# A change to a kernel

A Trainium2 kernel in raw Bass. Each change is traced through the code before it is run; then its result is given, and at the end why.

## The inputs

From the reference program:

~~~python
kernel_name = 'mk_decoder_postln_d1_seqx_r4_8b5b1a'
~~~

The reference program's inputs, by name, type and shape:

~~~text
x: float32 [16, 256, 256]
ctx_768: float32 [16, 256, 192]
L0_attn_mu_k: float32 [256]
L0_attn_mu_v: float32 [256]
L0_attn_mu_r: float32 [256]
L0_attn_Wk: float32 [256, 256]
L0_attn_Wv: float32 [256, 256]
L0_attn_Wr: float32 [256, 256]
L0_attn_W_out: float32 [256, 256]
L0_attn_w: float32 [256]
L0_attn_u: float32 [256]
L0_xattn_Wq: float32 [256, 256]
L0_xattn_bq: float32 [256]
L0_xattn_Wk: float32 [192, 256]
L0_xattn_bk: float32 [256]
L0_xattn_Wv: float32 [192, 256]
L0_xattn_bv: float32 [256]
L0_xattn_Wo: float32 [256, 256]
L0_xattn_bo: float32 [256]
L0_ffn_w_gate: float32 [16, 256]
L0_ffn_w1_e: float32 [16, 128, 256]
L0_ffn_w3_e: float32 [16, 128, 256]
L0_ffn_w2_e: float32 [16, 256, 128]
L0_ffn_w1_s: float32 [256, 256]
L0_ffn_w3_s: float32 [256, 256]
L0_ffn_w2_s: float32 [256, 256]
~~~

## The kernel

This version passes the check below. Parts that the changes do not touch are left out, as marked.

~~~python
from contextlib import ExitStack
import numpy as np
import concourse.bass as bass
from concourse import mybir
F32 = mybir.dt.float32
F32R = mybir.dt.float32r
ACT = mybir.ActivationFunctionType
ALU = mybir.AluOpType
AX = mybir.AxisListType
P = 128
L, TOK, D = 16, 256, 256
CKV = 192
CP = CKV // 2
NT = TOK // P
ND = D // P
HEADS, HD = 16, 16
HG = P // HD
E, F = 16, 128
GROUPS, TOPG, TOPK = 4, 2, 4
# ... lines 20 to 25 left out
QUAD = 4
RING = 6
PAIRS = L * HEADS // 2
class Event:
    def __init__(self, sem, per):
        self.sem, self.per = sem, per
    def at(self, l, k=None):
        return l * self.per + (self.per if k is None else k)
# ... lines 34 to 38 left out
        self.k, self.first, self.steps, self.pair = k, first, steps, pair
        self.last = first + steps - 1
        self.blocks = NT * TOPK * steps + E
        self.pairs = self.blocks // 2
        self.cap = steps * TOK + P
        self.fill = steps * NT + 1
        self.dump = E * self.cap
EPOCHS = [Epoch(0, 0, 9, 0), Epoch(1, 9, 6, 44)]
DENSE = L - 1
ROUTED = sum(e.pairs for e in EPOCHS)
UNITS = ROUTED + E
EPOCH_OF = [e for e in EPOCHS for _ in range(e.steps)]
PAIR_EPOCH = [e for e in EPOCHS for _ in range(e.pairs)]
PLANS = {e.last + 2: e for e in EPOCHS}
PLAN_PARTS = [0, 3, 8, PLANNED]
def slot_of(s, g):
# ... lines 55 to 79 stand in the diff
            return ctx.enter_context(nc.sbuf_tensor(name, shape, dt))
        def bank(name):
            return ctx.enter_context(nc.psum_tensor(name, [P, 512], F32))
        def sem(name):
            return ctx.enter_context(nc.semaphore(name))
        def event(name, per=1):
            return Event(sem(name), per)
        Wp = sb("Wp", [P, 5, ND, D])
        WK, WV, WR, WOUT, WQ = range(5)
        Wo = sb("Wo", [P, ND, D])
# ... lines 90 to 100 left out
        numb = sb("numb", [P, 2 * E])
# ... lines 102 to 117 left out
        x1b = sb("x1b", [P, 2, NT, D])
# ... lines 119 to 125 left out
        PT = sb("PT", [P, RING, NT, TOK])
# ... lines 127 to 130 left out
        pair = sb("pair", [P, NT * GROUPS, 6])
        gsum = sb("gsum", [P, NT, GROUPS])
        ggt = sb("ggt", [P, NT, GROUPS, GROUPS])
        geq = sb("geq", [P, NT, GROUPS, GROUPS])
        grank = sb("grank", [P, NT * GROUPS])
# ... lines 136 to 154 stand in the diff
        comb = sb("comb", [P, NT, E])
        st = sb("st", [P, 7, NT, 6])
# ... lines 157 to 169 stand in the diff
        bend = sb("bend", [P, E])
        bshift = sb("bshift", [P, E + 1])
        bhot = sb("bhot", [P, E + 1])
        bof = sb("bof", [P, 1])
        bcol = sb("bcol", [P, 2])
        fetch_of = sb("fetch_of", [1, 2 * ROUTED], mybir.dt.int32)
# ... lines 176 to 182 stand in the diff
            return b[:, :].rearrange("p (n c) -> p n c", n=n)
        cut = bS[:, :, :].rearrange("p m (t k) -> p m t k", t=NT)
# ... lines 185 to 190 left out
        s_zero = sem("s_zero")
# ... lines 192 to 198 left out
        s_wo = sem("s_wo")
        s_base = sem("s_base")
        s_bv = sem("s_bv")
        s_again = [sem(f"s_again{n}") for n in range(BASES)]
# ... lines 203 to 205 left out
        s_out = [sem(f"s_out{n}") for n in range(BASES)]
        s_sent = [sem("s_sent0"), sem("s_sent1")]
        s_pad = sem("s_pad")
        s_fill = sem("s_fill")
        s_last = sem("s_last")
        s_xb = [sem(f"s_xb{n}") for n in range(XBUFS)]
        s_yb = [sem(f"s_yb{n}") for n in range(4)]
        s_yg = [sem(f"s_yg{n}") for n in range(AHEAD)]
# ... lines 214 to 254 left out
        d_z2 = event("d_z2")
        d_x2 = event("d_x2")
# ... lines 257 to 262 left out
        d_slots = event("d_slots")
# ... lines 264 to 268 left out
        d_acc = event("d_acc")
# ... lines 270 to 272 left out
        p_cnt = event("p_cnt")
# ... lines 274 to 285 stand in the diff
        d_t2 = event("d_t2")
# ... lines 287 to 289 left out
        p_slot = event("p_slot")
        a_y = event("a_y")
        d_sum = event("d_sum", TOPK)
# ... lines 293 to 295 left out
        d_last = event("d_last")
        block = ctx.enter_context(nc.Block())
        STEPS = range(-2, L)
        TAILS = range(TAIL, END)
        def gu_bank(i):
            return bT if i >= FIRST and i % 2 else bY
        def x_bank(i):
            return bM if i > FIRST and i % 2 else bC
        def late(i):
            return i + 1 >= FIRST
        def hid(i):
            return Sc[:, 0, 0, i % 2].rearrange("p (b f) -> p b f", b=2) if i >= FIRST else hidb[:, :, :]
# ... lines 308 to 314 stand in the diff
            return p_slot.at(k - FIRST)
        @block.sync
        def _(sp):
# ... lines 318 to 343 left out
            sp.dma_start(Wo[:, :, :], wo.rearrange("(j p) d -> p j d", p=P)).then_inc(s_wo, 16)
            load_turned(1)
            for n, w in enumerate((w1, w3)):
# ... lines 347 to 364 stand in the diff
                    sp.wait_ge(d_rows.sem, d_rows.at(e.k))
                    for p in range(2):
                        sp.wait_ge(s_sent[p], 16 * NT * TOPK * ((e.last + 2 - p) // 2))
# ... lines 368 to 385 stand in the diff
                sp.wait_ge(s_base, 16 * (l + 1))
                sp.dma_start(acc[:, l % BASES], Base[l]).then_inc(s_again[l % BASES], 16)
            def store(l):
                sp.wait_ge(d_norm.sem, d_norm.at(l))
                sp.dma_start(out[l].rearrange("(t p) d -> p t d", p=P), acc[:, l % BASES]).then_inc(s_out[l % BASES], 16)
            def slot(s, g):
                a, b, t, u = s + 1, s + 2, s - 1, slot_of(s, g)
                i = u - START
                if s in PLANS and g == 1:
                    pad(PLANS[s])
                if 0 <= s < E // 2 and g in (1, 6):
                    fill(2 * s + g // 6)
                if 0 <= a < L and 0 <= b < L and g == 4:
                    if s + 3 < L:
                        load_turned(s + 3)
# ... lines 401 to 408 stand in the diff
                if 0 <= i < ROUTED:
                    fetch(i + XBUFS)
                if 0 <= t < L and g == 7:
                    sp.wait_ge(d_acc.sem, d_acc.at(t))
                    sp.dma_start(Base[t], stg[:, :, :]).then_inc(s_base, 16)
# ... lines 414 to 425 stand in the diff
                    load_base(BASE_AT[u])
            for s in STEPS:
                for g in range(8):
# ... lines 429 to 440 stand in the diff
        @block.tensor
        def _(pe):
# ... lines 443 to 477 left out
            def context_v(s):
                if s >= 2:
                    pe.wait_ge(d_slots.sem, d_slots.at(s - 2))
                if s + 1 < L:
                    pe.wait_ge(a_thr.sem, a_thr.at(s + 1))
                if s in PLANS:
                    pe.wait_ge(d_plan.sem, d_plan.at(PLANS[s].k, 1))
# ... lines 485 to 622 left out
            def values(q):
                s, i, m = q // 4, q % 4 // 2, q % 2
                pe.wait_ge(a_pt.sem, a_pt.at(QUAD * q + QUAD - 1))
                if q % 4 == 0:
                    pe.wait_ge(a_v.sem, a_v.at(s))
                    if s:
                        pe.wait_ge(a_o.sem, a_o.at(s - 1))
                for k in range(NT):
                    for c in range(QUAD):
                        v = Vs[:, k, QUAD * i + c].rearrange("p b f -> p (b f)")[:, m * HD:m * HD + HB]
                        last = mm(cols(bO)[HB * c:HB * (c + 1), i, :], v, PT[:, (QUAD * q + c) % RING, k, :],
                                  start=(m == 0 and k == 0), stop=(m == 1 and k == NT - 1))
                last.then_inc(p_av.sem, 1)
# ... lines 636 to 717 left out
            def slot(s, g):
                n, a, b, t = 8 * s + g, s + 1, s + 2, s - 1
                i = slot_of(s, g) - START
                heads, A, B, T = 0 <= n < PAIRS, 0 <= a < L, 0 <= b < L, 0 <= t < L
# ... lines 722 to 782 left out
            def tail(u):
                i = u - START
                if i == FIRST:
                    turn_rows(i + 1)
                if i < UNITS:
                    last = gate_up(i, weights.get(i))
                load_weights(i + 1, 0)
                if i + 2 < ROUTED:
                    last = turn_rows(i + 2)
                if late(i - 2) and i - 2 < UNITS:
                    last = turn_hidden(i - 2)
                if late(i - 4):
                    last = down(i - 4, weights.pop(i - 4, None))
                last.then_inc(p_slot.sem, 1)
                load_weights(i + 1, 1)
                if u == TAIL:
                    values(PAIRS // 2 - 1)
                if u in LAST_T:
                    t_chunk(DENSE, LAST_T[u])
                if u == LAST_COUNT:
                    count(EPOCHS[1])
                if u == LAST_TURN:
                    turn_plan(EPOCHS[1])
# ... lines 806 to 812 left out
        def _(act):
            fn = act.activation
            M = bM[:, :]
            def flat(t):
                return t.rearrange("p a b -> p (a b)")
# ... lines 818 to 840 left out
            def copy_v(s):
# ... lines 842 to 844 left out
                for t in range(NT):
                    v = M[:, t * D:(t + 1) * D].rearrange("p (i c m f) -> p i c m f", i=ND, m=2, c=QUAD)
                    put = Vs[:, t].rearrange("p (i c) b f -> p i c b f", c=QUAD)
# ... lines 848 to 850 left out
            def copy_x1(s):
                act.wait_ge(p_x1T.sem, p_x1T.at(s))
                fn(flat(x1T), M, ACT.Copy).then_inc(a_x1T.sem, 1)
# ... lines 854 to 868 left out
            def copy_probs(n, m):
# ... lines 870 to 873 left out
                fn(flat(PT[:, h % RING]), bT[:, :], ACT.Copy).then_inc(a_pt.sem, 1)
            def copy_out(s):
# ... lines 876 to 878 left out
                fn(flat(ao[:, :, :]), bO[:, :], ACT.Copy).then_inc(a_o.sem, 1)
            def t_chunk(s, n):
                if n == 0:
                    act.wait_ge(p_rT.sem, p_rT.at(s))
                    fn(rT[:, :], bU[0:HEADS, 0:TOK], ACT.Copy).then_inc(a_rT.sem, 1)
                elif n == 3:
                    act.wait_ge(p_x2T.sem, p_x2T.at(s))
                    fn(flat(x2T[:, :, :]), bU[:, :], ACT.Copy).then_inc(a_x2T.sem, 1)
                elif n == 4:
                    act.wait_ge(p_gate.sem, p_gate.at(s))
                    fn(gth[:, :], bU[:, 0:NT * E], ACT.Tanh, scale=0.5).then_inc(a_gate.sem, 1)
                elif n in (5, 6):
                    c = n - 5
# ... lines 892 to 899 stand in the diff
                    act.wait_ge(p_slot.sem, slot_done(max(i - 2, FIRST)))
                else:
                    act.wait_ge(p_xb.sem, p_xb.at(i))
                    if i >= 2:
                        act.wait_ge(p_gu.sem, p_gu.at(i - 2))
# ... lines 905 to 910 stand in the diff
                else:
# ... lines 912 to 914 left out
                fn(tgb[:, :, :], cols(gu_bank(i))[:, :, 0:F], ACT.Tanh, scale=0.5).then_inc(a_tg.sem, 1)
            def copy_hidden(i):
                if late(i):
                    act.wait_ge(p_slot.sem, slot_done(i + 2))
# ... lines 919 to 924 left out
                fn(turned(i), (bS[:, 0] if late(i) else bC)[:, 0:2 * P].rearrange("p (b t) -> p b t", b=2), ACT.Copy).then_inc(a_h.sem, 1)
            def copy_y(i):
                if late(i):
                    act.wait_ge(p_slot.sem, slot_done(i + 4))
# ... lines 929 to 939 stand in the diff
                i = slot_of(s, g) - START
                heads, A, B, T = 0 <= n < PAIRS, 0 <= a < L, 0 <= b < L, 0 <= t < L
                if 0 <= i < ROUTED:
# ... lines 943 to 980 left out
            def tail(u):
                i = u - START
                if i == FIRST:
                    copy_rows(i)
                else:
                    if i == FIRST + 1:
                        copy_rows(i)
                    if i + 1 < ROUTED:
                        copy_rows(i + 1)
                    if late(i - 3) and i - 3 < UNITS:
                        copy_hidden(i - 3)
                    if late(i - 5) and i - 5 < ROUTED:
                        copy_y(i - 5)
                    if i - 1 < UNITS:
                        tanh_gate(i - 1)
                if u == TAIL:
                    copy_out(DENSE)
                if u in LAST_T:
                    t_chunk(DENSE, LAST_T[u])
# ... lines 1000 to 1005 left out
        def _(dve):
            stt, tt, ts = dve.scalar_tensor_tensor, dve.tensor_tensor, dve.tensor_scalar
            M = cols(bM)
            def flat(t):
                return t.rearrange("p a b -> p (a b)")
            def moments(n, s, src):
                for t in range(NT):
                    last = dve.bn_stats(st[:, n, t, :], src[:, t, :])
                last.then_inc(d_st[n].sem, 1)
                dve.wait_ge(s_zero, 1)
                dve.wait_ge(d_st[n].sem, d_st[n].at(s))
                for t in range(NT):
                    last = dve.bn_aggr(mv[:, n, t, :], st[:, n, t, :])
                last.then_inc(d_mv[n].sem, 1)
                dve.wait_ge(d_mv[n].sem, d_mv[n].at(s))
                ts(vpe[:, n, :], mv[:, n, :, 1], EPS, None, ALU.add).then_inc(d_vpe[n].sem, 1)
            def norm(n, s, src, dst, done):
                dve.wait_ge(g_rstd[n].sem, g_rstd[n].at(s))
# ... lines 1024 to 1029 stand in the diff
            dve.memset(mhalf[:, :], -0.5)
            dve.memset(ones[:, :], 1.0)
            dve.memset(taken[:, 0, :], 0.0)
            dve.memset(Vs[:, :, :, :, :].rearrange("p t g b f -> p (t g) b f")[:, :, 1, :], 0.0).then_inc(s_zero, 1)
            dve.wait_ge(s_vec, 16)
            dve.wait_ge(s_const, 16 * 4)
            dve.tensor_reduce(heads_of[:, :], idn[:, :].rearrange("p (h d) -> p h d", d=HD), AX.X, ALU.add).then_inc(s_mask, 1)
            dve.wait_ge(s_mask, 1)
            dve.tensor_reduce(mask[:, :], heads_of[:, :].rearrange("p (c m) -> p m c", m=2), AX.X, ALU.add).then_inc(s_mask, 1)
            dve.wait_ge(s_mask, 2)
            ts(mask[:, :], mask[:, :], SCALE, None, ALU.mult).then_inc(s_mask, 1)
# ... lines 1041 to 1052 left out
            def fold_bv():
                dve.wait_ge(p_bv.sem, 1)
                dve.tensor_copy(Sc[:, 1, 1, 0], bU[:, 0:D]).then_inc(d_bo.sem, 1)
                dve.wait_ge(p_bv.sem, 2)
                tt(bo_row[:, :], bo_row[:, :], bU[:, D:2 * D], ALU.add).then_inc(d_bo.sem, 1)
            def weigh_k(s):
# ... lines 1059 to 1062 left out
                tt(ekv, ek, M, ALU.mult).then_inc(d_ekv.sem, 1)
# ... lines 1064 to 1067 left out
            def finish_wkv(s):
                dve.wait_ge(a_thr.sem, a_thr.at(s))
                stt(flat(num), flat(thr), 1.0, flat(num), ALU.add, ALU.mult).then_inc(d_num.sem, 1)
# ... lines 1071 to 1073 left out
                tt(num, num, den, ALU.mult).then_inc(d_wkv.sem, 1)
            def add_x(s):
                dve.wait_ge(p_wout.sem, p_wout.at(s))
                dve.wait_ge(s_x, 16 * (s + 1))
                stt(x1[:, :, :], M, 0.5, x1[:, :, :], ALU.mult, ALU.add).then_inc(d_z1.sem, 1)
                dve.wait_ge(d_z1.sem, d_z1.at(s))
                moments(0, s, x1)
            def clip(n):
# ... lines 1082 to 1086 left out
                ts(Sc[:, n % 3].rearrange("p m t k -> p (m t k)"), flat(bS[:, :, :]), CLAMP, -CLAMP, ALU.min, ALU.max).then_inc(d_clip.sem, 1)
                dve.wait_ge(d_clip.sem, d_clip.at(n))
                dve.tensor_reduce(flat(nmx[:, n % 3]), Sc[:, n % 3].rearrange("p m t k -> p (m t) k"), AX.X, ALU.max, negate=True).then_inc(d_max.sem, 1)
            def t_chunk(s, n):
# ... lines 1091 to 1093 left out
                elif n == 1:
                    dve.wait_ge(p_R.sem, p_R.at(s))
                    dve.wait_ge(a_o.sem, a_o.at(s))
                    tt(ao[:, :, :], ao[:, :, :], cols(bU), ALU.mult).then_inc(d_ao.sem, 1)
                elif n == 2:
                    dve.wait_ge(p_wo.sem, p_wo.at(s))
                    dve.wait_ge(g_x1b.sem, g_x1b.at(s))
# ... lines 1101 to 1107 stand in the diff
                    step[0] += 1
                    ins.then_inc(d_route.sem, 1)
                    return step[0]
                def after(k):
                    dve.wait_ge(d_route.sem, d_route.at(s, k))
# ... lines 1113 to 1127 left out
                elif part == 1:
# ... lines 1129 to 1132 left out
                    off = grank[:, :].rearrange("p (g a) -> p g a", a=1).to_broadcast([P, NT * GROUPS, EG])
                    after(did(tt(m4, v, off, ALU.add)))
                    for t in range(NT):
                        last = dve.max(top[:, t, :], msk[:, t, :])
                    after(did(last))
                    for t in range(NT):
# ... lines 1139 to 1149 stand in the diff
                    did(dve.reciprocal(wrec[:, :], wrec[:, :]))
                elif s == DENSE:
                    after(step[0])
                    by = top[:, :, 0:TOPK].rearrange("p t (k a) -> p t k a", a=1).to_broadcast([P, NT, TOPK, E])
                    after(did(tt(place[:, :, :, :], hot[:, :, :, :], by, ALU.mult)))
                    after(did(dve.tensor_reduce(comb[:, :, :], place[:, :, :, :].rearrange("p t k e -> p t e k"), AX.X, ALU.add)))
                    by = wrec[:, :].rearrange("p (t a) -> p t a", a=1).to_broadcast([P, NT, E])
                    tt(comb[:, :, :], comb[:, :, :], by, ALU.mult).then_inc(d_comb.sem, 1)
                else:
# ... lines 1159 to 1162 left out
                    wt = wrec[:, :].rearrange("p (t a) -> p t a", a=1).to_broadcast([P, NT, TOPK])
                    tt(wtok[:, s, :].rearrange("p (t k) -> p t k", k=TOPK), top[:, :, 0:TOPK], wt, ALU.mult)
                    dve.wait_ge(p_pos.sem, p_pos.at(s))
                    for t in range(NT):
                        at = bM[:, t * E:(t + 1) * E].rearrange("p (a e) -> p a e", a=1).to_broadcast([P, TOPK, E])
# ... lines 1168 to 1177 stand in the diff
                h = stg[:, c, :]
                stt(h, h, 1.0, bU[:, 0:TOK], ALU.add, ALU.mult).then_inc(d_sh1.sem, 1)
                dve.wait_ge(d_sh1.sem, d_sh1.at(s, c + 1))
# ... lines 1181 to 1187 stand in the diff
                stt(tgb[:, :, :], tgb[:, :, :], 1.0, g[:, :, 0:F], ALU.add, ALU.mult).then_inc(d_t1.sem, 1)
                dve.wait_ge(d_t1.sem, d_t1.at(i))
                if i == FIRST:
                    dve.wait_ge(p_t.sem, p_t.at(2 * PAIRS - 1))
                elif i > FIRST:
                    dve.wait_ge(p_slot.sem, slot_done(i))
                elif i:
                    dve.wait_ge(p_h.sem, p_h.at(i - 1))
                if i < ROUTED:
                    tt(hid(i), tgb[:, :, :], g[:, :, F:2 * F], ALU.mult).then_inc(d_t2.sem, 1)
# ... lines 1198 to 1204 left out
            def sum_dense():
                dve.wait_ge(p_slot.sem, slot_done(UNITS + 3))
                dve.wait_ge(d_acc.sem, d_acc.at(DENSE))
# ... lines 1208 to 1212 left out
            def plan(e, part):
                step = [PLAN_PARTS[part]]
                def did(ins):
                    step[0] += 1
                    ins.then_inc(d_plan.sem, 1)
                def after():
                    dve.wait_ge(d_plan.sem, d_plan.at(e.k, step[0]))
                def row(t, n):
# ... lines 1221 to 1223 left out
                if part == 0:
# ... lines 1225 to 1228 left out
                    if e.k == 0:
                        stt(pad_of[:, :], numb[:, 0:E], float(e.cap), got, ALU.mult, ALU.add).then_inc(d_pads.sem, 1)
# ... lines 1231 to 1248 left out
                else:
# ... lines 1250 to 1261 left out
                    did(ts(bcol[:, 1:2], bcol[:, 1:2], float(2 * 2 * F), None, ALU.add))
                    ts(bcol[:, 0:1], bcol[:, 0:1], float(e.dump), None, ALU.min).then_inc(d_cols.sem, 1)
                assert step[0] == PLAN_PARTS[part + 1]
            def tables(e):
                dve.wait_ge(p_cols.sem, p_cols.at(e.k))
# ... lines 1267 to 1305 stand in the diff
                        dve.wait_ge(d_sum.sem, d_sum.at(j, k))
                    stt(total[:, t, :], yg[:, j % AHEAD, k, :], wtok[:, l, q:q + 1], total[:, t, :], ALU.mult, ALU.add).then_inc(d_sum.sem, 1)
                if t:
                    dve.wait_ge(d_sum.sem, d_sum.at(j))
# ... lines 1310 to 1317 stand in the diff
            def slot(s, g):
                n, a, b, t, u = 8 * s + g, s + 1, s + 2, s - 1, slot_of(s, g)
                i = u - START
                A, B, T = 0 <= a < L, 0 <= b < L, 0 <= t < L
# ... lines 1322 to 1329 left out
                if s in PLANS and g == 0:
                    for part in range(3):
                        plan(PLANS[s], part)
                if T and g == 1:
                    t_chunk(t, 1)
                if A and g == 1:
                    finish_wkv(a)
# ... lines 1337 to 1354 stand in the diff
                    weigh_k(b)
                if T and g == 7:
                    shared_hidden(t, 1)
                if 0 <= i < ROUTED:
# ... lines 1359 to 1366 left out
            def tail(u):
                i = u - START
                if u == TAIL:
                    t_chunk(DENSE, 0)
                if FIRST < i <= UNITS:
                    hidden(i - 1)
                if u in LAST_T and LAST_T[u] in (1, 2):
# ... lines 1374 to 1390 stand in the diff
                    shared_sum(DENSE)
                if u == SUMMED:
                    sum_dense()
                if u in HALF_AT:
                    combine(HALF_AT[u])
            for s in STEPS:
                for g in range(8):
                    slot(s, g)
# ... lines 1399 to 1405 stand in the diff
            def rsqrt(n, s):
                pool.wait_ge(d_vpe[n].sem, d_vpe[n].at(s))
                pool.tensor_tensor(rstd[:, n, :], vpe[:, n, :], mhalf[:, :], ALU.pow).then_inc(g_rstd[n].sem, 1)
            def final_rsqrt(l):
                rsqrt(2 + l % 4, l // 4)
            def mixes(s):
# ... lines 1412 to 1417 left out
                for m in range(3):
# ... lines 1419 to 1421 left out
                    pool.tensor_tensor(mix[:, m], dx, mu, ALU.mult).then_inc(g_dmix.sem, 1)
                    pool.wait_ge(g_dmix.sem, g_dmix.at(s, m + 1))
                    pool.tensor_tensor(mix[:, m], mix[:, m], before, ALU.add).then_inc(g_mix.sem, 1)
            def sums(s):
# ... lines 1426 to 1428 left out
                pool.tensor_tensor(den, ek, by, ALU.mult).then_inc(g_den.sem, 1)
                pool.tensor_tensor(num, ekv, by, ALU.mult).then_inc(g_den.sem, 1)
# ... lines 1431 to 1435 left out
                pool.tensor_tensor(Sd, Sd, by, ALU.mult).then_inc(g_state.sem, 1)
                pool.tensor_tensor(Sn, Sn, by, ALU.mult).then_inc(g_state.sem, 1)
# ... lines 1438 to 1440 left out
            def send(s, part):
                if not 0 <= s < DENSE:
                    return
                if s == EPOCHS[1].first and part == 0:
                    pool.wait_ge(s_fill, 16 * E)
# ... lines 1446 to 1454 stand in the diff
                pool.wait_ge(d_x1.sem, d_x1.at(s))
                if s >= 2:
                    pool.wait_ge(d_z2.sem, d_z2.at(s - 2))
# ... lines 1458 to 1507 stand in the diff
    a = {k: np.asarray(v) for k, v in inputs.items()}
    at, xa, ff = "L0_attn_", "L0_xattn_", "L0_ffn_"
# ... lines 1510 to 1539 left out
        args.append(nc.dram_tensor(name, v.shape, mybir.dt.from_np(v.dtype), kind="ExternalInput").ap())
# ... lines 1541 to 1543 left out
~~~

## The check

Each version is built for the chip and then run in the instruction-level simulator with its race detector on. The run must end, and the outputs must be finite and agree with the reference within bounds. A version can fail by a data race, a semaphore race, a deadlock, NaN or inf, wrong values, a read of memory that it has not written, or a refusal by the build. The simulator fills memory that was never written with NaN and refuses most reads of bytes that still belong to an earlier tile. The race detector takes semaphore waits and drains, with what follows from them, as order. Queue order serves between TensorE's matmuls and transposes, except in the row-tile case below; on another engine it does not order a compute instruction's write after an earlier compute instruction's read, whatever the distance. It also counts as data races, when nothing orders them, two engines on one PSUM bank and 32-partition quadrant, reads included; two matmuls from different row tiles of one tiling mode into one bank and quadrant; and two Pool instructions in which different Q7 cores both read or both write the same 16 partitions, the cores being counted from each operand's start partition. A wait on an engine's compute instruction covers its earlier compute instructions. Most reads of SBUF or PSUM bytes last written under another tensor's name are refused, padding included.

## Change 1, to the kernel above

~~~diff
--- before.py
+++ after.py
@@ -55,25 +55,30 @@
     return 8 * (s + 2) + g
 START = slot_of(11, 6)
 TAIL = slot_of(L, 0)
-AHEAD, LATE, BASES, XBUFS = 4, 3, 5, 3
+AHEAD, LATE, BASES, XBUFS, IDS = 3, 1, 5, 3, 12
+ROW = D + 16
+SPARE = DENSE * TOK * TOPK
 LAST_T = {TAIL: 0, TAIL + 1: 1, TAIL + 2: 2, TAIL + 4: 3, TAIL + 5: 4, TAIL + 9: 5, TAIL + 10: 6, TAIL + 11: 8}
 LAST_NORM = TAIL + 3
 LAST_ROUTER = {TAIL + 6: 0, TAIL + 7: 1, TAIL + 8: 2}
 LAST_COUNT, LAST_TURN, LAST_TABLES = TAIL + 1, TAIL + 5, TAIL + 6
 LAST_PLAN = {TAIL + 2: 0, TAIL + 3: 1, TAIL + 4: 2}
-LAST_LOCATE = {TAIL + 7: 0, TAIL + 8: 1}
 FIRST = TAIL - START
-COMBINED = [START + EPOCHS[0].pairs + 7 + 17 * j // 10 for j in range(NT * DENSE)]
+LOADED = [START + EPOCHS[0].pairs + 6 + 3 * j // 2 for j in range(NT * EPOCHS[0].steps)]
+LOADED += [START + ROUTED + 6 + j for j in range(NT * EPOCHS[1].steps)]
+LOAD_AT = {u: j for j, u in enumerate(LOADED)}
+COMBINED = [u + 1 for u in LOADED]
 HALF_AT = {u: j for j, u in enumerate(COMBINED)}
-STORE_AT = {COMBINED[NT * l] + 2: l - LATE for l in range(LATE, DENSE)}
+RSQRT_AT = {COMBINED[NT * l + 1]: l for l in range(DENSE)}
+STORE_AT = {COMBINED[NT * l] + 1: l - LATE for l in range(LATE, DENSE)}
 BASE_AT = {TAIL + 6 + l: l for l in range(BASES)}
-BASE_AT.update({COMBINED[NT * (l - 2)] + 4: l for l in range(BASES, DENSE)})
+BASE_AT.update({COMBINED[NT * (l - 2)] + 1: l for l in range(BASES, DENSE)})
 SUMMED = START + UNITS + 4
 END = max(COMBINED[-1], SUMMED) + 1
 VECS = ["mu_k", "mu_v", "mu_r", "w", "u", "bq", "bk"]
 def decoder_layer(nc, x, xT, ctxT, vecs, rows, wproj, wctx, wo, w1, w3, w2, wg, ident, sel, sel2, picks, below, out):
-    Xs = [nc.dram_tensor(f"Xs{e.k}", (e.dump + P, D), F32).ap() for e in EPOCHS]
-    Ys = [nc.dram_tensor(f"Ys{e.k}", (e.blocks * P, D), F32).ap() for e in EPOCHS]
+    Xs = [nc.dram_tensor(f"Xs{e.k}", (e.dump + P, ROW), F32).ap() for e in EPOCHS]
+    Yt = nc.dram_tensor("Yt", (SPARE, D), F32).ap()
     Base = nc.dram_tensor("Base", (L, P, NT, D), F32).ap()
     with ExitStack() as ctx:
         def sb(name, shape, dt=F32):
@@ -136,19 +141,18 @@
         msk = sb("msk", [P, NT, E])
         top = sb("top", [P, NT, 8])
         topi = sb("topi", [P, NT, 8], mybir.dt.uint32)
-        eids = sb("eids", [P, L, NT * TOPK])
+        eids = sb("eids", [P, NT * TOPK])
         hot = sb("hot", [P, NT, TOPK, E])
         picked = sb("picked", [P, NT, E])
         taken = sb("taken", [P, 2, E])
         place = sb("place", [P, NT, TOPK, E])
-        spots = sb("spots", [P, L, NT * TOPK])
-        found = sb("found", [P, 4 * NT * TOPK])
+        spots = sb("spots", [P, NT * TOPK])
         wsum = sb("wsum", [P, NT])
         wrec = sb("wrec", [P, NT])
         slots = sb("slots", [P, 2, NT * TOPK], mybir.dt.uint32)
-        yslots = sb("yslots", [P, L, NT * TOPK], mybir.dt.uint32)
+        dests = sb("dests", [P, IDS, 2], mybir.dt.uint32)
         wtok = sb("wtok", [P, L, NT * TOPK])
-        x2 = sb("x2", [P, 2, NT, D])
+        x2 = sb("x2", [P, 2, NT, ROW])
         x2T = ao
         stg = sb("stg", [P, 2, TOK])
         acc = sb("acc", [P, BASES, NT, D])
@@ -157,13 +161,14 @@
         mv = sb("mv", [P, 7, NT, 2])
         vpe = sb("vpe", [P, 7, NT])
         rstd = sb("rstd", [P, 7, NT])
-        xb = sb("xb", [P, XBUFS, 2, D])
+        xb = sb("xb", [P, XBUFS, 2, ROW])
         xbT = sb("xbT", [P, 2, ND, 2, P])
         tgb = sb("tgb", [P, 2, F])
         hidb = sb("hidb", [P, 2, F])
         hTb = sb("hTb", [P, 2, P])
-        yb = sb("yb", [P, 2, 2, D])
+        yb = sb("yb", [P, 4, 2, D])
         yg = sb("yg", [P, AHEAD, TOPK, D])
+        blank = yg[:, 0].rearrange("p k d -> p (k d)")[:, 0:ROW]
         bcnt = sb("bcnt", [P, E])
         bnum = sb("bnum", [P, E])
         bfirst = sb("bfirst", [P, E + 1])
@@ -176,7 +181,6 @@
         w_of = sb("w_of", [1, 2 * ROUTED], mybir.dt.int32)
         pad_of = sb("pad_of", [P, E], mybir.dt.int32)
         spare = stg[:, :, :].rearrange("p c t -> p (c t)")
-        dig = spare.rearrange("p (q e) -> p q e", e=E)
         bS = ctx.enter_context(nc.psum_tensor("bS", [P, 2, 512], F32))
         bU, bC, bY, bT, bO, bM = (bank(n) for n in ("bU", "bC", "bY", "bT", "bO", "bM"))
         def cols(b, n=2):
@@ -274,12 +278,13 @@
         d_plan = event("d_plan", PLANNED)
         d_cols = event("d_cols")
         p_cols = event("p_cols")
-        d_find = event("d_find")
-        d_yslots = event("d_yslots")
+        g_dest = event("g_dest", TOPK)
+        s_blank = sem("s_blank")
         d_pads = event("d_pads")
         d_rows = event("d_rows")
         p_xb = event("p_xb")
         a_xb = event("a_xb")
+        a_dest = event("a_dest")
         p_gu = event("p_gu")
         a_tg = event("a_tg")
         d_t1 = event("d_t1")
@@ -308,7 +313,7 @@
         def turned(i):
             return Sc[:, 0, 1, i % 2].rearrange("p (b t) -> p b t", b=2) if late(i) else hTb[:, :, :]
         def y_rows(i):
-            return PT[:, i % 4] if late(i) else yb[:, i % 2]
+            return PT[:, i % 4] if late(i) else yb[:, i % 4]
         def plan_bank(e):
             return bM if e.last + 3 < L else bO
         def slot_done(k):
@@ -347,18 +352,19 @@
                 for j in range(ND):
                     sp.dma_start(W13[:, j, :, n, :], w[j * P:(j + 1) * P].rearrange("p (c f) -> p c f", f=F)).then_inc(s_ffn, 16)
             sp.dma_start(W2[:, :, :], w2.rearrange("c p h -> p c h")).then_inc(s_ffn, 16)
-            sp.wait_ge(s_wo, 16)
+            sp.wait_ge(s_zero, 1)
+            sp.wait_ge(s_blank, 1)
             for e in EPOCHS:
-                sp.dma_start(Xs[e.k][e.dump:e.dump + P], Wo[:, 0, :]).then_inc(s_pad, 16)
+                sp.dma_start(Xs[e.k][e.dump:e.dump + P], blank).then_inc(s_pad, 16)
             def fill(n):
                 e = EPOCHS[1]
                 sp.dma_start(Xs[e.k][n * e.cap:(n + 1) * e.cap].rearrange("(r p) d -> p r d", p=P),
-                             Wo[:, 0:1, :].to_broadcast([P, e.cap // P, D])).then_inc(s_fill, 16)
+                             blank.rearrange("p (a d) -> p a d", a=1).to_broadcast([P, e.cap // P, ROW])).then_inc(s_fill, 16)
             def pad(e):
                 sp.wait_ge(d_pads.sem, d_pads.at(e.k))
                 for n in range(E):
                     row = sp.value_load(pad_of[0:1, n:n + 1], min_val=0, max_val=e.dump - P)
-                    sp.dma_start(Xs[e.k][bass.ds(row, P)], Wo[:, 0, :]).then_inc(s_pad, 16)
+                    sp.dma_start(Xs[e.k][bass.ds(row, P)], blank).then_inc(s_pad, 16)
             def fetch(i):
                 e = PAIR_EPOCH[i]
                 if i == e.pair:
@@ -368,18 +374,24 @@
                     sp.wait_ge(s_pad, 16 * (len(EPOCHS) + E))
                     if e.k:
                         sp.wait_ge(s_fill, 16 * E)
-                if i - XBUFS > FIRST:
-                    sp.wait_ge(p_slot.sem, slot_done(max(i - XBUFS - 2, FIRST)))
-                elif i >= XBUFS:
-                    sp.wait_ge(p_xb.sem, p_xb.at(i - XBUFS))
+                if i >= XBUFS:
+                    sp.wait_ge(a_dest.sem, a_dest.at(i - XBUFS))
                 for b in range(2):
                     row = sp.value_load(fetch_of[0:1, 2 * i + b:2 * i + b + 1], min_val=0, max_val=e.dump)
                     sp.dma_start(xb[:, i % XBUFS, b, :], Xs[e.k][bass.ds(row, P)]).then_inc(s_xb[i % XBUFS], 16)
-            def put(i):
-                e = PAIR_EPOCH[i]
-                r = 2 * (i - e.pair) * P
-                sp.wait_ge(a_y.sem, a_y.at(i))
-                sp.dma_start(Ys[e.k][r:r + 2 * P].rearrange("(b p) d -> p b d", p=P), y_rows(i)).then_inc(s_yb[i % 4], 16)
+            def load_rows_of(j):
+                l, t = divmod(j, NT)
+                e = EPOCH_OF[l]
+                if j == NT * e.first:
+                    for p in range(4):
+                        sp.wait_ge(s_yb[p], 32 * ((e.pair + e.pairs + 3 - p) // 4))
+                if j == 0:
+                    sp.wait_ge(s_pad, 16 * (len(EPOCHS) + E))
+                    sp.wait_ge(s_fill, 16 * E)
+                if j >= AHEAD:
+                    sp.wait_ge(d_sum.sem, d_sum.at(j - AHEAD))
+                first = TOPK * (l * TOK + t * P)
+                sp.dma_start(yg[:, j % AHEAD], Yt[first:first + TOPK * P].rearrange("(p k) d -> p k d", k=TOPK)).then_inc(s_yg[j % AHEAD], 16)
             def load_base(l):
                 if l >= BASES:
                     sp.wait_ge(s_out[l % BASES], 16 * (l // BASES))
@@ -401,8 +413,6 @@
                     load_context(b)
                 if 0 <= a < L and 0 <= b < L and g == 5:
                     load_rows(b)
-                if 0 <= i - 2 < ROUTED:
-                    put(i - 2)
                 if i == -2:
                     for k in range(XBUFS):
                         fetch(k)
@@ -414,12 +424,11 @@
             def tail(u):
                 i = u - START
                 if i == FIRST:
-                    put(i - 2)
                     fetch(i + 3)
-                if late(i - 5) and i - 5 < ROUTED:
-                    put(i - 5)
                 if i + 4 < ROUTED:
                     fetch(i + 4)
+                if u in LOAD_AT:
+                    load_rows_of(LOAD_AT[u])
                 if u in STORE_AT:
                     store(STORE_AT[u])
                 if u in BASE_AT:
@@ -429,12 +438,10 @@
                     slot(s, g)
             for u in TAILS:
                 tail(u)
+            sp.wait_ge(d_last.sem, 1)
+            sp.dma_start(out[DENSE].rearrange("(t p) d -> p t d", p=P), stg[:, :, :]).then_inc(s_last, 16)
             for l in range(DENSE - LATE, DENSE):
-                if l not in STORE_AT.values():
-                    store(l)
-                if l == DENSE - LATE:
-                    sp.wait_ge(d_last.sem, 1)
-                    sp.dma_start(out[DENSE].rearrange("(t p) d -> p t d", p=P), stg[:, :, :]).then_inc(s_last, 16)
+                store(l)
             for p in range(BASES):
                 sp.wait_ge(s_out[p], 16 * ((DENSE + BASES - 1 - p) // BASES))
             sp.wait_ge(s_last, 16)
@@ -892,8 +899,6 @@
                     act.wait_ge(p_sg.sem, p_sg.at(s, c + 1))
                     if s:
                         act.wait_ge(s_base, 16 * s)
-                    if s + 1 in PLANS:
-                        act.wait_ge(d_yslots.sem, d_yslots.at(PLANS[s + 1].k))
                     fn(stg[:, c, :], bU[:, 0:TOK], ACT.Tanh, scale=0.5).then_inc(a_stg.sem, 1)
             def copy_rows(i):
                 if i > FIRST:
@@ -905,6 +910,7 @@
                 if i == FIRST + 1:
                     act.wait_ge(p_gu.sem, p_gu.at(i - 2))
                 fn(xbT[:, i % 2].rearrange("p j b t -> p (j b t)"), x_bank(i)[:, :], ACT.Copy).then_inc(a_xb.sem, 1)
+                fn(dests[:, i % IDS], xb[:, i % XBUFS, :, D], ACT.Copy).then_inc(a_dest.sem, 1)
             def tanh_gate(i):
                 if i >= FIRST:
                     act.wait_ge(p_slot.sem, slot_done(i))
@@ -929,11 +935,11 @@
                     if not late(i - 1):
                         act.wait_ge(p_av.sem, p_av.at(4 * L - 1))
                     if late(i - 4):
-                        act.wait_ge(s_yb[i % 4], 16 * (i // 4))
+                        act.wait_ge(s_yb[i % 4], 32 * (i // 4))
                 else:
                     act.wait_ge(p_y.sem, p_y.at(i))
-                    if i >= 2:
-                        act.wait_ge(s_yb[(i - 2) % 4], 16 * ((i - 2) // 4 + 1))
+                    if i >= 4:
+                        act.wait_ge(s_yb[i % 4], 32 * (i // 4))
                 fn(flat(y_rows(i)), bS[:, 1] if late(i) else bC[:, :], ACT.Copy).then_inc(a_y.sem, 1)
             def slot(s, g):
                 n, a, b, t = 8 * s + g, s + 1, s + 2, s - 1
@@ -1024,6 +1030,8 @@
                 for t in range(NT):
                     last = ts(dst[:, t, :], src[:, t, :], mv[:, n, t, 0:1], rstd[:, n, t:t + 1], ALU.subtract, ALU.mult)
                 last.then_inc(done.sem, 1)
+            dve.memset(blank, 0.0)
+            dve.memset(x2[:, :, :, D:ROW], 0.0)
             dve.memset(xTs[:, 1], 0.0)
             dve.memset(Sd, 0.0)
             dve.memset(Sn, 0.0)
@@ -1101,7 +1109,7 @@
                     if s >= 2:
                         dve.wait_ge(s_sent[s % 2], 16 * NT * TOPK * (s // 2))
                         dve.wait_ge(d_acc.sem, d_acc.at(s - 2))
-                    tt(x2[:, s % 2], x1b[:, s % 2], cols(bU), ALU.add).then_inc(d_z2.sem, 1)
+                    tt(x2[:, s % 2, :, 0:D], x1b[:, s % 2], cols(bU), ALU.add).then_inc(d_z2.sem, 1)
             def router(s, part):
                 step = [ROUTER_SIGNALS[part]]
                 def did(ins):
@@ -1139,11 +1147,11 @@
                         last = dve.max_index(topi[:, t, :], top[:, t, :], msk[:, t, :])
                     after(did(last))
                     dve.tensor_reduce(wsum[:, :], top[:, :, 0:TOPK], AX.X, ALU.add)
-                    after(did(dve.tensor_copy(eids[:, s, :].rearrange("p (t k) -> p t k", k=TOPK), topi[:, :, 0:TOPK])))
+                    after(did(dve.tensor_copy(eids[:, :].rearrange("p (t k) -> p t k", k=TOPK), topi[:, :, 0:TOPK])))
                     ts(wrec[:, :], wsum[:, :], 1e-6, 2.0, ALU.add, ALU.mult)
                     if s == 0:
                         dve.wait_ge(s_numb, 3)
-                    e1 = eids[:, s, :].rearrange("p (q a) -> p q a", a=1).to_broadcast([P, NT * TOPK, E])
+                    e1 = eids[:, :].rearrange("p (q a) -> p q a", a=1).to_broadcast([P, NT * TOPK, E])
                     e2 = numb[:, 0:E].rearrange("p (a e) -> p a e", a=1).to_broadcast([P, NT * TOPK, E])
                     after(did(tt(hot[:, :, :, :].rearrange("p t k e -> p (t k) e"), e1, e2, ALU.is_equal)))
                     did(dve.tensor_reduce(picked[:, :, :], hot[:, :, :, :].rearrange("p t k e -> p t e k"), AX.X, ALU.add))
@@ -1168,10 +1176,10 @@
                         last = tt(place[:, t], hot[:, t], at, ALU.mult)
                     after(did(last))
                     tt(taken[:, 1 - s % 2, :], picked[:, 0, :] if fresh else taken[:, 1 - s % 2, :], picked[:, 1, :], ALU.add)
-                    after(did(dve.tensor_reduce(spots[:, s, :], place[:, :, :, :].rearrange("p t k e -> p (t k) e"), AX.X, ALU.add)))
+                    after(did(dve.tensor_reduce(spots[:, :], place[:, :, :, :].rearrange("p t k e -> p (t k) e"), AX.X, ALU.add)))
                     if s >= 2:
                         dve.wait_ge(s_sent[s % 2], 16 * NT * TOPK * (s // 2))
-                    stt(slots[:, s % 2, :], eids[:, s, :], float(EPOCH_OF[s].cap), spots[:, s, :], ALU.mult, ALU.add).then_inc(d_slots.sem, 1)
+                    stt(slots[:, s % 2, :], eids[:, :], float(EPOCH_OF[s].cap), spots[:, :], ALU.mult, ALU.add).then_inc(d_slots.sem, 1)
                 assert step[0] == ROUTER_SIGNALS[part + 1], step[0]
             def shared_hidden(s, c):
                 dve.wait_ge(a_stg.sem, a_stg.at(s, c + 1))
@@ -1181,7 +1189,7 @@
                 tt(h, h, bU[:, TOK:2 * TOK], ALU.mult).then_inc(d_sh2.sem, 1)
             def shared_sum(s):
                 dve.wait_ge(p_sy.sem, p_sy.at(s))
-                stt(spare, bU[:, :], 0.5, flat(x2[:, s % 2]), ALU.mult, ALU.add).then_inc(d_acc.sem, 1)
+                stt(stg[:, :, :], cols(bU), 0.5, x2[:, s % 2, :, 0:D], ALU.mult, ALU.add).then_inc(d_acc.sem, 1)
             def hidden(i):
                 g = cols(gu_bank(i))
                 dve.wait_ge(a_tg.sem, a_tg.at(i))
@@ -1267,39 +1275,12 @@
                 r = 2 * e.pair
                 dve.tensor_copy(fetch_of[0:1, r:r + e.blocks], plan_bank(e)[0:1, 0:e.blocks])
                 dve.tensor_copy(w_of[0:1, r:r + e.blocks], plan_bank(e)[0:1, P:P + e.blocks]).then_inc(d_rows.sem, 1)
-            def locate(e, part):
-                find = [sum(4 * -(-f.steps // 4) - 1 for f in EPOCHS[:e.k]) + 4 * part]
-                def did(ins):
-                    find[0] += 1
-                    ins.then_inc(d_find.sem, 1)
-                def after():
-                    dve.wait_ge(d_find.sem, find[0])
-                l = e.first + 4 * part
-                n = min(4, e.last + 1 - l)
-                q = n * NT * TOPK
-                which = eids[:, l:l + n].rearrange("p l (q a) -> p (l q) a", a=1).to_broadcast([P, q, E])
-                names = numb[:, 0:E].rearrange("p (a e) -> p a e", a=1).to_broadcast([P, q, E])
-                begin = bfirst[:, 0:E].rearrange("p (a e) -> p a e", a=1).to_broadcast([P, q, E])
-                if l > e.first:
-                    after()
-                did(tt(dig[:, 0:q], which, names, ALU.is_equal))
-                after()
-                did(tt(dig[:, 0:q], dig[:, 0:q], begin, ALU.mult))
-                after()
-                did(dve.tensor_reduce(found[:, 0:q], dig[:, 0:q], AX.X, ALU.add))
-                after()
-                last = stt(yslots[:, l:l + n].rearrange("p l q -> p (l q)"), found[:, 0:q], float(P),
-                           spots[:, l:l + n].rearrange("p l q -> p (l q)"), ALU.mult, ALU.add)
-                if l + n > e.last:
-                    last.then_inc(d_yslots.sem, 1)
-                else:
-                    did(last)
             def combine(j):
                 l, t = divmod(j, NT)
                 total = acc[:, l % BASES]
                 if t == 0:
                     dve.wait_ge(s_again[l % BASES], 16 * (l // BASES + 1))
-                dve.wait_ge(s_yg[j % AHEAD], 16 * TOPK * (j // AHEAD + 1))
+                dve.wait_ge(s_yg[j % AHEAD], 16 * (j // AHEAD + 1))
                 for k in range(TOPK):
                     q = t * TOPK + k
                     if k:
@@ -1310,8 +1291,6 @@
                     moments(2 + l % 4, l // 4, total)
                 elif l >= LATE:
                     finish(l - LATE)
-                if j == NT * DENSE - 2:
-                    finish(DENSE - LATE)
             def finish(l):
                 total = acc[:, l % BASES]
                 norm(2 + l % 4, l // 4, total, total, d_norm)
@@ -1337,18 +1316,15 @@
                 if T and g == 2:
                     t_chunk(t, 2)
                     dve.wait_ge(d_z2.sem, d_z2.at(t))
-                    moments(1, t, x2[:, t % 2])
+                    moments(1, t, x2[:, t % 2, :, 0:D])
                 if A and g == 2:
                     add_x(a)
                 if T and g == 3:
-                    norm(1, t, x2[:, t % 2], x2[:, t % 2], d_x2)
+                    norm(1, t, x2[:, t % 2, :, 0:D], x2[:, t % 2, :, 0:D], d_x2)
                 if A and g == 3:
                     norm(0, a, x1, x1, d_x1)
                 if s in PLANS and g == 3:
                     tables(PLANS[s])
-                if s in PLANS and g == 4:
-                    for part in range(-(-PLANS[s].steps // 4)):
-                        locate(PLANS[s], part)
                 if T and g == 6:
                     shared_hidden(t, 0)
                 if B and g == 6:
@@ -1374,17 +1350,15 @@
                     t_chunk(DENSE, LAST_T[u])
                 if u == LAST_NORM - 1:
                     dve.wait_ge(d_z2.sem, d_z2.at(DENSE))
-                    moments(1, DENSE, x2[:, DENSE % 2])
+                    moments(1, DENSE, x2[:, DENSE % 2, :, 0:D])
                 if u == LAST_NORM:
-                    norm(1, DENSE, x2[:, DENSE % 2], x2[:, DENSE % 2], d_x2)
+                    norm(1, DENSE, x2[:, DENSE % 2, :, 0:D], x2[:, DENSE % 2, :, 0:D], d_x2)
                 if u in LAST_PLAN:
                     plan(EPOCHS[1], LAST_PLAN[u])
                 if u == LAST_TABLES:
                     tables(EPOCHS[1])
                 if u in LAST_ROUTER:
                     router(DENSE, LAST_ROUTER[u])
-                if u in LAST_LOCATE:
-                    locate(EPOCHS[1], LAST_LOCATE[u])
                 if u in LAST_T and LAST_T[u] in (5, 6):
                     shared_hidden(DENSE, LAST_T[u] - 5)
                 if u in LAST_T and LAST_T[u] == 8:
@@ -1399,7 +1373,7 @@
             for u in TAILS:
                 tail(u)
             norm(6, 0, stg, stg, d_last)
-            for l in range(DENSE - LATE + 1, DENSE):
+            for l in range(DENSE - LATE, DENSE):
                 finish(l)
         @block.gpsimd
         def _(pool):
@@ -1446,9 +1420,16 @@
                 if part == 0:
                     pool.wait_ge(d_slots.sem, d_slots.at(s))
                     pool.wait_ge(d_x2.sem, d_x2.at(s))
-                for q in range(2 * part, 2 * part + 2):
+                sent = NT * TOPK * (s // 2) + NT * part
+                if sent:
+                    pool.wait_ge(s_sent[s % 2], 16 * sent)
+                pool.iota(x2[:, s % 2, :, D:D + 1], [[TOPK * P, NT], [0, 1]], base=TOPK * TOK * s + part, channel_multiplier=TOPK,
+                          allow_small_or_imprecise_dtypes=True).then_inc(g_dest.sem, 1)
+                pool.wait_ge(g_dest.sem, g_dest.at(s, part + 1))
+                for t in range(NT):
+                    q = t * TOPK + part
                     pool.indirect_dma_start(Xs[EPOCH_OF[s].k], bass.IndirectOffsetOnAxis(ap=slots[:, s % 2, q:q + 1], axis=0),
-                                            x2[:, s % 2, q // TOPK, :], None).then_inc(s_sent[s % 2], 16)
+                                            x2[:, s % 2, t, :], None).then_inc(s_sent[s % 2], 16)
             def add_bo(s):
                 if s == 0:
                     pool.wait_ge(d_bo.sem, 2)
@@ -1458,50 +1439,63 @@
                 for n in range(NT):
                     last = pool.tensor_tensor(x1b[:, s % 2, n, :], x1[:, n, :], bo_row[:, :], ALU.add)
                 last.then_inc(g_x1b.sem, 1)
-            def gather(j):
-                l, t = divmod(j, NT)
-                e = EPOCH_OF[l]
-                if j == NT * e.first:
-                    pool.wait_ge(d_yslots.sem, d_yslots.at(e.k))
-                    for p in range(4):
-                        pool.wait_ge(s_yb[p], 16 * ((e.pair + e.pairs + 3 - p) // 4))
-                if j >= AHEAD:
-                    pool.wait_ge(d_sum.sem, d_sum.at(j - AHEAD))
-                for k in range(TOPK):
-                    q = t * TOPK + k
-                    pool.indirect_dma_start(yg[:, j % AHEAD, k, :], None, Ys[e.k],
-                                            bass.IndirectOffsetOnAxis(ap=yslots[:, l, q:q + 1], axis=0)).then_inc(s_yg[j % AHEAD], 16)
-                if t and j > AHEAD:
-                    final_rsqrt((j - AHEAD) // NT)
+            def scatter(i):
+                pool.wait_ge(a_y.sem, a_y.at(i))
+                for b in range(2):
+                    pool.indirect_dma_start(Yt, bass.IndirectOffsetOnAxis(ap=dests[:, i % IDS, b:b + 1], axis=0),
+                                            y_rows(i)[:, b, :], None, bounds_check=SPARE - 1, oob_is_err=False).then_inc(s_yb[i % 4], 16)
             def step(s):
                 a, b, t = s + 1, s + 2, s - 1
                 A, B, T = 0 <= a < L, 0 <= b < L, 0 <= t < L
+                def pairs(g):
+                    if slot_of(s, g) - START - 2 >= 0:
+                        scatter(slot_of(s, g) - START - 2)
+                pairs(0)
                 send(s - 2, 0)
+                pairs(1)
+                pairs(2)
                 if T:
                     rsqrt(1, t)
                 send(s - 2, 1)
                 if A:
                     rsqrt(0, a)
+                pairs(3)
+                if A:
                     add_bo(a)
+                pairs(4)
                 send(s - 2, 2)
                 if B:
                     mixes(b)
+                pairs(5)
                 send(s - 2, 3)
+                pairs(6)
                 if B:
                     sums(b)
+                pairs(7)
+            def tail(u):
+                i = u - START
+                if i == FIRST:
+                    scatter(i - 2)
+                if late(i - 5) and i - 5 < ROUTED:
+                    scatter(i - 5)
+                if u == LAST_NORM - 1:
+                    rsqrt(1, DENSE)
+                if 0 <= u - TAIL < TOPK:
+                    send(DENSE - 1, u - TAIL)
+                if u in RSQRT_AT:
+                    final_rsqrt(RSQRT_AT[u])
             pool.iota(numb[:, :], [[1, 2 * E]], base=0, channel_multiplier=0, allow_small_or_imprecise_dtypes=True).then_inc(s_numb, 1)
             pool.iota(ahead[:, :], [[1, P]], base=0, channel_multiplier=-1, allow_small_or_imprecise_dtypes=True).then_inc(s_numb, 1)
             pool.iota(index[:, :], [[1, 1]], base=0, channel_multiplier=1, allow_small_or_imprecise_dtypes=True).then_inc(s_numb, 1)
             pool.wait_ge(s_zero, 1)
+            pool.iota(blank[:, D:D + 1], [[1, 1]], base=SPARE, channel_multiplier=0, allow_small_or_imprecise_dtypes=True).then_inc(s_blank, 1)
             pool.wait_ge(s_vec, 16)
             pool.wait_ge(s_decay, 1)
-            for s in range(-2, L + 1):
+            for s in STEPS:
                 step(s)
-            for j in range(NT * DENSE):
-                gather(j)
+            for u in TAILS:
+                tail(u)
             rsqrt(6, 0)
-            for l in range(DENSE - AHEAD // NT, DENSE):
-                final_rsqrt(l)
 def kernel(**inputs):
     import concourse.bacc as _bacc
     from concourse.bass_utils import run_bass_kernel_spmd as _run
~~~

### Trace

1. Diff in order.
 - Constants: AHEAD 3, LATE 1, IDS 12, ROW 272, SPARE 15360; new LOADED, COMBINED, RSQRT_AT, STORE_AT and BASE_AT.
 - DRAM: Xs rows are 272 wide; one `Yt` replaces two Ys.
 - SBUF: eids and spots shrink, found and yslots go, `dests` arrives, x2 and xb widen, yb has 4 buffers, `blank` aliases yg[:,0].
 - Semaphores: g_dest, s_blank and a_dest arrive; d_find and d_yslots go.
 - SP: pads come from blank, fetch waits on a_dest, put goes, load_rows_of comes.
 - ACT: the d_yslots wait goes, copy_rows writes dests, copy_y waits on s_yb in units of 32.
 - DVE: two memsets, 0:D slices of x2, locate removed, finish moved.
 - Pool: iota in send, scatter replaces gather, tail added.

2. Numbers. START = 8*13+6 = 110, TAIL = 144, FIRST = 34. Epoch 0 has 88 blocks (44 pairs) and epoch 1 has 64 (32 pairs), so ROUTED = 76 and UNITS = 92. `late(i)` begins at i = 33. In units of i, LOADED is 50, 51, 53, ... 75, then 82 to 93; COMBINED is one later. SUMMED is 96, and END admits 96.

3. Space. Bytes per partition: eids -480, spots -480, found -128, yslots -512, dests +96, x2 +256, xb +384, yb +4096, yg -4096. The net is -864. Semaphores: three new, two gone, and one fewer s_yg, so the count is unchanged.

4. Does the carried destination match the load? The iota gives 1024*s + part + 512*t + 4*p = 4*(256s+128t+p)+part. The load takes `first = TOPK * (l * TOK + t * P)` as `(p k)`, the same index. The largest value is 15359, exact in fp32, and ACT casts it to uint32. Pad rows hold 15360, above `bounds_check=SPARE - 1` with `oob_is_err=False`, so they are dropped.

5. Who writes blank, and can yg overwrite it early? DVE clears 272 columns before the s_zero increment; Pool waits on s_zero, writes column D and raises s_blank; SP waits on both. The first load into yg[0] waits s_pad 16*18 (two dump pads and 16 for epoch 0; PLANS key 16 is outside STEPS) and s_fill 256. Closed. x2 columns D:272 are cleared before s_zero too, so each sent row is fully written.

6. x2 column D under reuse: part k's iota waits s_sent[s%2] for 16*(8*(s//2)+2k). For s=14, part 3 that is 16*62, exactly all earlier sends of that parity. g_dest then orders the iota before both DMAs. Send 14 runs in Pool tails i=34..37. DVE overwrites x2[1] for s=15 after s_sent[1] reaches 16*56, and send 13 was issued in step 15. This holds.

7. xb reuse: fetch(i) waits a_dest.at(i-3). That ACT copy follows the wait on PE's turn (p_xb, or p_slot in the tail), and itself reads column D. Trips 3, 36 and 75 wait for counts 1, 34 and 73. PE and ACT readers are both covered.

8. Yt reads: j=0 at i=50 waits each s_yb for 32*11 = 352. Pair 44 reuses s_yb[0], but `copy_y(44)` first waits 352, so its increments cannot stand in for pair 40. j=18 at i=82 waits 608, and pair 75 is scattered at i=80. All four rows per token of the epoch are then written. Epoch 1 scatters go to other rows.

9. yg and acc: load j waits d_sum.at(j-3). STORE_AT covers l=0..13, the last at i=94, and store(14) follows the loop. load_base(5) waits s_out[0] 16, stored well before. final_rsqrt(l) follows combine(2l+1), and finish(l) comes at the next even j or at the end. No cycle appears. The Pool scatter waits on a_y sit two slots behind; the printed DVE consumers of the rsqrts are in g=3, after Pool's `pairs(2)`. Some mixes consumers are left out.

10. dests reuse: can copy_rows(i) overwrite indices that scatter(i-12) still uses? In the regular tail, tail i writes dests for pair i+1, replacing pair i-11. Before it, copy_y(i-6) and copy_y(i-7) ran; copy_y(i-7) waits `s_yb[...]` for 32*((i-7)//4), covering pair i-11. At i=60, pair 49 is covered by copy_y(53) waiting 32*13 = 416 on s_yb[1]. The steady state is sound.

11. The crossing into the late phase. y_rows moves from yb to PT at pair 33, and the late branch has `if late(i - 4): act.wait_ge(s_yb[i % 4], 32 * (i // 4))`. late(i-4) is true only from i=37, so copy_y(33), (34), (35) and (36) wait on no s_yb. That is enough for y_rows, whose PT buffers are fresh. For dests it must be checked.
 - copy_y(29) waits s_yb[1] >= 224: pairs 1..25 of that residue.
 - Tail i=40 calls copy_rows(41), writing dests[41%12 = 5], the slot of pair 29.
 - The next s_yb[1] wait on ACT is copy_y(37) >= 288, in tail i=42.
 So ACT writes slot 5 with no completion wait for scatter(29). Likewise copy_rows(42), (43) and (44), at i=41, 42 and 43, replace pairs 30, 31 and 32; the covering waits are in copy_y(38), (39) and (40), at i=43, 44 and 45, after the writes. Pair 33 is covered by copy_y(37) before copy_rows(45).

12. Is there another path from scatter(29)'s completion to ACT at i=40? SP's s_yb wait is at i=50. fetch(41) waits a_dest only. Pool's rsqrt(1, DENSE) at i=36 reaches ACT through DVE's norm and p_x2T, which shows that Pool had issued scatters 29 to 32. Pool's waits on s_sent name other DMAs, and the Trainium skill's DMA page says that completion is not FIFO per issuing engine and that only the full 16 means "all data landed". The remaining doubt is whether the offset read belongs to the DMA until completion or to issue on Pool; in the second case the rsqrt path orders it. The skill does not say how the offsets are timed for this check.

13. Weighing. Addresses, counts, space and drain order close. The place left open is `dests[:, i % IDS]` at pairs 41 to 44 against scatters 29 to 32: a write after a read with no wait on s_yb. Its real distance in time is long, so values would likely be right, but a race detector judges order and not distance. The forecast is a data race on dests, tempered by the doubt about when offsets count as read.

Verdict before the run: it fails with a data race (chance of passing: 45 in 100).

### Result

The version passed the check. It also gave the right result on a Trainium2 chip.

## Why change 1 passed

A near version failed with a data race:

~~~text
RaceCondition: Single-core race (core 0)
WRITE(Yt) without proper synchronization with prior op WRITE(Yt) that updates s_yb2 to 112, but this WRITE only waited on s_yb2 >= 96. Both are SDMA packets (numbered per (queue, engine) ring, over the whole run, in the order their producers registered them): prior is packet #124 on SWDGE queue 0 (qPoolDynamic) engine 2; current is packet #129 on SWDGE queue 0 (qPoolDynamic) engine 0: different SDMA engines of one queue, and nothing but a waited semaphore orders packets across engines. Remedy: wait the earlier DMA's semaphore before issuing the later one, or keep every packet of one destinatio [cut]
[cut]
~~~

From that version to this one:

~~~diff
--- before.py
+++ after.py
@@ -79,5 +79,5 @@
 def decoder_layer(nc, x, xT, ctxT, vecs, rows, wproj, wctx, wo, w1, w3, w2, wg, ident, sel, sel2, picks, below, out):
     Xs = [nc.dram_tensor(f"Xs{e.k}", (e.dump + P, ROW), F32).ap() for e in EPOCHS]
-    Yt = nc.dram_tensor("Yt", (SPARE + P, D), F32).ap()
+    Yt = nc.dram_tensor("Yt", (SPARE, D), F32).ap()
     Base = nc.dram_tensor("Base", (L, P, NT, D), F32).ap()
     with ExitStack() as ctx:
@@ -1444,5 +1444,5 @@
                 for b in range(2):
                     pool.indirect_dma_start(Yt, bass.IndirectOffsetOnAxis(ap=dests[:, i % IDS, b:b + 1], axis=0),
-                                            y_rows(i)[:, b, :], None).then_inc(s_yb[i % 4], 16)
+                                            y_rows(i)[:, b, :], None, bounds_check=SPARE - 1, oob_is_err=False).then_inc(s_yb[i % 4], 16)
             def step(s):
                 a, b, t = s + 1, s + 2, s - 1
@@ -1489,5 +1489,5 @@
             pool.iota(index[:, :], [[1, 1]], base=0, channel_multiplier=1, allow_small_or_imprecise_dtypes=True).then_inc(s_numb, 1)
             pool.wait_ge(s_zero, 1)
-            pool.iota(blank[:, D:D + 1], [[1, 1]], base=SPARE, channel_multiplier=1, allow_small_or_imprecise_dtypes=True).then_inc(s_blank, 1)
+            pool.iota(blank[:, D:D + 1], [[1, 1]], base=SPARE, channel_multiplier=0, allow_small_or_imprecise_dtypes=True).then_inc(s_blank, 1)
             pool.wait_ge(s_vec, 16)
             pool.wait_ge(s_decay, 1)
~~~

The most fragile place is the padding rows. Blocks contain rows that no token filled, and `scatter` sends every row of a block to `Yt`. Real rows carry 1024*s + 512*t + 4*p + part, unique up to 15359, so their writes never overlap.

Padding rows all carry one index, from `pool.iota(blank[:, D:D + 1], [[1, 1]], base=SPARE, channel_multiplier=0, ...)`: 15360. `bounds_check=SPARE - 1, oob_is_err=False` drops them, so `Yt` needs only SPARE rows.

The near version gave padding rows the indices SPARE to SPARE + 127 in a `Yt` of SPARE + P rows, without a bounds check. Padding rows from different blocks then hit the same dump rows. The message shows two `Yt` writes. The earlier raises s_yb2 to 112, while the later waited only for 96, which is pairs 2, 6 and 10. The earlier is likely block 0 of pair 14, the later likely its block 1 or a scatter soon after. The rule, from the message and the DMA page, is that only a waited semaphore orders packets across engines.

Reuse of `dests` also holds. Pool has issued scatters 29 to 32 before `send(14, 0)`, and `send(14, 1)` waits for that send's full count.

The trace in hindsight. Step 12 is right that "Pool's waits on s_sent name other DMAs", but it went wrong in stopping there, since reuse of `dests` needs the end of reads, and a later DMA's full count can show that too. The DMA page says that when a later descriptor on one queue and engine completes, earlier ones have finished reading. `pool.wait_ge(s_sent[s % 2], 16 * sent)` for `send(14, 1)`, at i=35, thus follows the reads of scatters 29 to 32. If Pool reads the offsets at issue, they are ordered as well.

`rsqrt(1, DENSE)` at i=36 passes this on through DVE's `norm` at i=37 to ACT's `p_x2T` wait at i=38, before `copy_rows(41)` at i=40. Step 12 had found this path, yet step 13 turned an open doubt into a race. Which of the two readings the detector uses is not shown.

Step 4 closed addresses and bounds but never asked whether padding rows of two scatters could meet. The constant base and bounds check answer that in print. The other counts, 224, 288, 352, 416 and 608, hold on recount.

To carry over. When a scatter also carries padding rows, check that they are dropped or have rows of their own, since two unordered DMAs to one dump row race. For reuse of an offset buffer, follow later full-count waits on the same Pool queue for the end of reads.
